# Pacing of the expert-weight loads over the eight rotating load semaphores in a fused gated cross-attention and top-2 MoE kernel

A Trainium2 kernel in raw Bass, reviewed for correctness before it was run.

## The reference

~~~python
import numpy as np
import jax
import jax.numpy as jnp
def _softmax(x, axis=-1):
    return jax.nn.softmax(x, axis=axis)
def _gelu(x):
    return jax.nn.gelu(x, approximate=True)
def _silu(x):
    return jax.nn.silu(x)
def _sigmoid(x):
    return jax.nn.sigmoid(x)
def _layernorm(x, axis=-1, eps=1e-05):
    m = jnp.mean(x, axis=axis, keepdims=True)
    v = jnp.var(x, axis=axis, keepdims=True)
    return (x - m) / jnp.sqrt(v + eps)
def _scatter_add(tgt, idx, src, axis=0):
    return tgt.at[idx].add(src)
def _segment_sum(src, seg, n):
    return jax.ops.segment_sum(src, seg, n)
kernel_name = 'mk_flamingo_gated_d1_seqx_r4_4e5f4d'
def setup_inputs(seed: int=0):
    np.random.seed(seed)
    _w = jnp.asarray
    def _rec_inputs():
        import jax
        import jax.numpy as jnp
        _rk = jax.random.key(seed)
        x = -0.000125 + 0.9999 * jax.random.normal(jax.random.fold_in(_rk, 1), (8, 256, 512), jnp.float32)
        _lenS = 256 - jax.random.randint(jax.random.fold_in(_rk, 7), (8,), 0, max(1, 256 // 4) + 1, jnp.int32)
        _lenS2 = 256 - jax.random.randint(jax.random.fold_in(_rk, 8), (8,), 0, max(1, 256 // 4) + 1, jnp.int32)
        _ctx_2048P = jax.random.normal(jax.random.fold_in(_rk, 11), (8, 16, 512), jnp.float32)
        _ctx_2048c = jax.random.dirichlet(jax.random.fold_in(_rk, 511), 0.3 * jnp.ones((16,), jnp.float32), (8, 256))
        _ctx_2048t = jnp.einsum('bsk,bkd->bsd', _ctx_2048c, _ctx_2048P)
        _ctx_2048t = _ctx_2048t * jax.lax.rsqrt(jnp.mean(jnp.square(_ctx_2048t)) + 1e-12) * 0.953939
        ctx_2048 = -0.000514642 + 1.00011 * (_ctx_2048t + 0.3 * jax.random.normal(jax.random.fold_in(_rk, 611), (8, 256, 512), jnp.float32))
        _validS = jnp.arange(256)[None, :] < _lenS[:, None]
        _validS2 = jnp.arange(256)[None, :] < _lenS2[:, None]
        _causal = jnp.tril(jnp.ones((256, 256), dtype=bool))
        mask_BxS2_bk0 = jnp.logical_not(jnp.broadcast_to(_validS2[:, :], (8, 256)))
        _g = jax.random.normal(jax.random.fold_in(_rk, 9001), (2, 1), jnp.float32)
        _g = jnp.sign(_g) * jnp.maximum(jnp.abs(_g), 1.0) + (_g == 0) * 1.0
        g_xattn = _g[0]
        g_ffn = _g[1]
        return (x, ctx_2048, mask_BxS2_bk0, g_xattn, g_ffn)
    x, ctx_2048, mask_BxS2_bk0, g_xattn, g_ffn = _rec_inputs()
    def _L0_xattn_setup():
        import jax, jax.numpy as jnp
        import numpy as np
        key = jax.random.key(seed)
        k1, k2, k3 = jax.random.split(key, 3)
        B, S, D, M = (8, 512, 512, 128)
        hidden_states = jax.random.normal(k1, (B, S, D), dtype=jnp.float32)
        memory_tokens = jax.random.normal(k2, (B, M, D), dtype=jnp.float32)
        memory_mask = jax.random.randint(k3, (B, M), 0, 2).astype(jnp.bool_)
        return {'hidden_states': hidden_states, 'memory_tokens': memory_tokens, 'memory_mask': memory_mask}
    _L0_xattn_all = _L0_xattn_setup()
    _L0_xattn_in = {k: v for k, v in _L0_xattn_all.items() if k in ()}
    del _L0_xattn_all
    def _L0_ffn_setup():
        import jax, jax.numpy as jnp
        import numpy as np
        HIDDEN = 512
        INTER = 192
        NUM_EXPERTS = 8
        TOP_K = 2
        BATCH, SEQ = (1, 512)
        key = jax.random.key(seed)
        k_x, k_r, k_g, k_u, k_d = jax.random.split(key, 5)
        sH = 1.0 / np.sqrt(HIDDEN)
        sI = 1.0 / np.sqrt(INTER)
        return {'x': jax.random.normal(k_x, (BATCH, SEQ, HIDDEN), dtype=jnp.float32), 'w_router': jax.random.normal(k_r, (NUM_EXPERTS, HIDDEN), dtype=jnp.float32) * sH, 'w_gate': jax.random.normal(k_g, (NUM_EXPERTS, INTER, HIDDEN), dtype=jnp.float32) * sH, 'w_up': jax.random.normal(k_u, (NUM_EXPERTS, INTER, HIDDEN), dtype=jnp.float32) * sH, 'w_down': jax.random.normal(k_d, (NUM_EXPERTS, HIDDEN, INTER), dtype=jnp.float32) * sI}
    _L0_ffn_all = _L0_ffn_setup()
    _L0_ffn_in = {k: v for k, v in _L0_ffn_all.items() if k in ('w_router', 'w_gate', 'w_up', 'w_down')}
    del _L0_ffn_all
    return {'x': x, 'ctx_2048': ctx_2048, 'mask_BxS2_bk0': mask_BxS2_bk0, 'g_xattn': g_xattn, 'g_ffn': g_ffn, 'L0_ffn_w_router': _L0_ffn_in['w_router'], 'L0_ffn_w_gate': _L0_ffn_in['w_gate'], 'L0_ffn_w_up': _L0_ffn_in['w_up'], 'L0_ffn_w_down': _L0_ffn_in['w_down']}
def reference(x, ctx_2048, mask_BxS2_bk0, g_xattn, g_ffn, L0_ffn_w_router, L0_ffn_w_gate, L0_ffn_w_up, L0_ffn_w_down):
    import jax
    import jax.numpy as jnp
    def _L0_xattn_ref(hidden_states, memory_tokens, memory_mask):
        import jax, jax.numpy as jnp
        import numpy as np
        B, S, D = hidden_states.shape
        scale = 1.0 / jnp.sqrt(jnp.asarray(D, hidden_states.dtype))
        scores = jnp.einsum('bsd,bmd->bsm', hidden_states, memory_tokens) * scale
        neg_inf = jnp.asarray(-1e+30, scores.dtype)
        scores = jnp.where(memory_mask[:, None, :], scores, neg_inf)
        attn = jax.nn.softmax(scores, axis=-1)
        readout = jnp.einsum('bsm,bmd->bsd', attn, memory_tokens)
        valid_b = jnp.any(memory_mask, axis=-1)
        out = jnp.where(valid_b[:, None, None], readout, jnp.zeros_like(readout))
        return out
    def _L0_ffn_ref(x, w_router, w_gate, w_up, w_down):
        import jax, jax.numpy as jnp
        import numpy as np
        HIDDEN = 512
        INTER = 192
        NUM_EXPERTS = 8
        TOP_K = 2
        BATCH, SEQ = (1, 512)
        B, S, H = x.shape
        T = B * S
        xt = x.reshape(T, H)
        probs = jax.nn.softmax(xt @ w_router.T, axis=-1)
        top_v, top_i = jax.lax.top_k(probs, TOP_K)
        top_v = top_v / jnp.sum(top_v, axis=-1, keepdims=True)
        comb = jnp.zeros((T, NUM_EXPERTS), dtype=xt.dtype)
        comb = comb.at[jnp.arange(T)[:, None], top_i].add(top_v)
        g = jnp.einsum('th,eih->tei', xt, w_gate)
        u = jnp.einsum('th,eih->tei', xt, w_up)
        act = jax.nn.silu(g) * u
        out = jnp.einsum('tei,ehi,te->th', act, w_down, comb)
        return out.reshape(B, S, H)
    x = x + jnp.tanh(g_xattn[0]) * _L0_xattn_ref(_layernorm(x, axis=-1), ctx_2048, mask_BxS2_bk0)
    x = x + jnp.tanh(g_ffn[0]) * _L0_ffn_ref(_layernorm(x, axis=-1), L0_ffn_w_router, L0_ffn_w_gate, L0_ffn_w_up, L0_ffn_w_down)
    return x
_drawn_inputs = setup_inputs
def setup_inputs(seed=0):
    import zlib
    import numpy as np
    out = dict(_drawn_inputs(seed))
    spreads = {}
    factors = {}
    for name, (base, spread) in spreads.items():
        noise = np.random.default_rng([zlib.crc32(name.encode()), seed]).standard_normal(out[name].shape)
        drawn = base * np.exp(spread * noise) if base else spread * noise
        out[name] = jnp.asarray(drawn.astype(out[name].dtype))
    for name, factor in factors.items():
        out[name] = (out[name] * factor).astype(out[name].dtype)
    return out
~~~

## The kernel before

This version failed with a semaphore race:

~~~text
SemaphoreRace: Activation (I-1581) waits for semaphore $114 s_ws0 >= 64, which can be met by SP (I-157) (incremented it to 64) and also by SP (I-174) (incremented it to 80): on hardware the wait may pass after either.
~~~

Parts that the change does not touch are left out, as marked.

~~~python
import concourse.bass as bass
from concourse import mybir
from concourse.alu_op_type import AluOpType as ALU
from contextlib import ExitStack, nullcontext
B, S, D = 8, 256, 512
T = B * S
E, I = 8, 192
NTK = 16
NT = 39
NTP = 40
NF = 2 * T // 128
KC = 4
DW = 520
NB = 5
ROWS = T + 128 * NB
NU = 5 * E
NST = 8
SPLIT = [0, 1, 1] + [2] * 15 + [1] * 4
NUA = NU - 4
HOLD = [3, 5, 7, 9]
NXT = 7
EPS = 1e-5
RB = 6
AHEAD = 12
SCALE = float(D) ** -0.5
def flamingo(nc, x, ctxn, ctxt, mask, gates, wr, wgu, wd1, wd2, cst, cstb, out):
# ... lines 27 to 31 left out
    ACT = mybir.ActivationFunctionType
    AX = mybir.AxisListType
    x2s = nc.dram_tensor("x2s", [ROWS, DW], fp32, kind="Internal").ap()
    ctx = ExitStack()
    with ctx:
        def sb(name, shape, dt=fp32, where=None):
            return (where or ctx).enter_context(nc.sbuf_tensor(name, shape, dt))
        def pb(name):
            return ctx.enter_context(nc.psum_tensor(name, [128, 512], fp32))
        def sem(name):
            return ctx.enter_context(nc.semaphore(name))
# ... lines 43 to 49 left out
        CS = sb("CS", [128, 525])
# ... lines 51 to 64 left out
        CB = sb("CB", [128, 272], bf16)
# ... lines 66 to 68 left out
        ebr = CB[:, 264:272]
        WR = sb("WR", [128, KC, E])
        rs1 = sb("rs1", [128, 16])
        rs2 = sb("rs2", [128, 16])
        nb1 = sb("nb1", [128, 16])
        nb2 = sb("nb2", [128, 16])
        mv1 = sb("mv1", [128, 16, 2])
        mv2 = sb("mv2", [128, 16, 2])
        st = sb("st", [128, 2, 6])
        nmx = sb("nmx", [128, 16])
        rsum = sb("rsum", [128, 16])
        rinv = sb("rinv", [128, 16])
        GB = sb("GB", [128, 10])
        comb = sb("comb", [128, 16, E])
        Rn = sb("Rn", [128, 9, E], bf16)
        Rt = sb("Rt", [128, E], bf16)
        MS = sb("MS", [128, 8, 2, E], bf16)
        IXI = sb("IXI", [128, NTP], i32)
        ER = sb("ER", [1, NTP], i32)
        TF = sb("TF", [1, 39])
        TW = sb("TW", [1, 39])
        TN = sb("TN", [1, 3], i32)
        LN = sb("LN", [1, 1], i32)
        lnf = sb("lnf", [1, 1])
        a = ExitStack()
        X = sb("X", [128, NXT, D], where=a)
        CT = sb("CT", [128, 2, KC, S], where=a)
        CX = sb("CX", [128, 2, 2, D], where=a)
        XL = sb("XL", [128, D], where=a)
        XLT = sb("XLT", [128, 2, KC, 128], where=a)
        P = sb("P", [128, 2, S], where=a)
        PT = sb("PT", [128, 2, 2, 128], where=a)
        Y2 = sb("Y2", [128, 2, D], where=a)
        Y2T = sb("Y2T", [128, KC, 128], where=a)
        WS = sb("WS", [128, 2, 512], where=a)
        TA = sb("TA", [128, 4, 128], f32r, where=a)
        TB = sb("TB", [128, 4, 128], f32r, where=a)
        Z = Y2[:].rearrange("p i d -> p (i d)")[:, 0:DW]
        mrow = sb("mrow", [B, S], mybir.dt.uint8, where=a)
        mbf = P[0:B, 0, :]
        mb = sb("mb", [128, S], bf16, where=a)
        gr = sb("gr", [B, 2], where=a)
        gt = sb("gt", [B, 2], where=a)
        va = sb("va", [B, 1], where=a)
        gv = sb("gv", [B, 10], where=a)
        mx = sb("mx", [128, 2, 8], where=a)
        ix = sb("ix", [128, 2, 8], u32, where=a)
        dd = sb("dd", [128, 2, 1], where=a)
        e2 = sb("e2", [128, 2, 1], where=a)
        den = sb("den", [128, 2, 1], where=a)
        cc = sb("cc", [128, 2, 2], where=a)
        OH = sb("OH", [128, 2, 2, E], where=a)
        pc = sb("pc", [128, 2, 2, E], where=a)
        pr = sb("pr", [128, 2, 2, E], where=a)
        sl = sb("sl", [128, 2, 2], where=a)
        Qi = sb("Qi", [128, 2, 2], i32, where=a)
        rr = sb("rr", [128, 2, 2], where=a)
        nti = sb("nti", [128, E], i32, where=a)
        ntf = sb("ntf", [128, E], where=a)
        pn = sb("pn", [128, 2, E], where=a)
        sv = sb("sv", [128, 2], where=a)
        bad = sb("bad", [128, 1], where=a)
        jq = sb("jq", [128, 1], where=a)
        sel = sb("sel", [128, NTP], where=a)
        selE = sb("selE", [128, NTP, E], bf16, where=a)
        eq8 = lte[:, 1, :]
        Tsb = sb("Tsb", [128, 128], where=a)
        zz = P[:, 0, 0:NTP]
        a.close()
        b_ = ExitStack()
        NX = 6
        XG = sb("XG", [128, NX, DW], where=b_)
        XTh = sb("XTh", [128, 2, KC, 128], f32r, where=b_)
        XTl = sb("XTl", [128, 2, KC, 128], f32r, where=b_)
        SG = sb("SG", [128, 2, I], where=b_)
        H = sb("H", [128, 2, 256], where=b_)
        HTh = sb("HTh", [128, 2, 2, 128], f32r, where=b_)
        HTl = sb("HTl", [128, 2, 2, 128], f32r, where=b_)
        EJ = sb("EJ", [128, NTP, E], where=b_)
        cj8 = sb("cj8", [128, 2, E], where=b_)
        cj = sb("cj", [128, 4], where=b_)
        YT = sb("YT", [128, NB, D], where=b_)
        b_.close()
        A0, A1, S0, S1, PO, PL, PC, PTB = [pb(n) for n in ("A0", "A1", "S0", "S1", "PO", "PL", "PC", "PTB")]
        SC = [S0, S1]
        def LG(b):
            return PL if b < B - 1 else A0
        s_c = sem("s_c")
        s_m = sem("s_m")
        s_cb2 = sem("s_cb2")
        s_x = [sem(f"s_xb{i}") for i in range(NXT)]
        s_ct = [sem(f"s_ct{i}") for i in range(2)]
        s_cx = [sem(f"s_cx{i}") for i in range(2)]
        s_ws = [sem(f"s_ws{i}") for i in range(NST)]
        s_z = sem("s_z")
        s_zd = sem("s_zd")
        s_d = sem("s_d")
        s_gt = sem("s_gt")
        s_gv = sem("s_gv")
        s_gb = sem("s_gb")
        s_gbc = sem("s_gbc")
        s_mb = sem("s_mb")
        s_st1 = sem("s_st1")
        s_rs1 = sem("s_rs1")
        s_xl = sem("s_xl")
        s_nb1 = sem("s_nb1")
        s_nb2 = sem("s_nb2")
        s_t1 = sem("s_t1")
        s_xt = sem("s_xt")
        s_sc = sem("s_sc")
        s_mx = sem("s_mx")
        s_ex = sem("s_ex")
        s_tp = sem("s_tp")
        s_pt = sem("s_pt")
        s_pv = sem("s_pv")
        s_x2 = sem("s_x2")
        s_st2 = sem("s_st2")
        s_rs2 = sem("s_rs2")
        s_y2 = sem("s_y2")
        s_t2 = sem("s_t2")
        s_y2t = sem("s_y2t")
        s_rt = sem("s_rt")
        s_lc = sem("s_lc")
        s_dd = sem("s_dd")
        s_e2 = sem("s_e2")
        s_ms = sem("s_ms")
        s_rn = sem("s_rn")
        s_ms0 = sem("s_ms0")
        s_cum = sem("s_cum")
        s_cr = sem("s_cr")
        s_cb = sem("s_cb")
        s_oh = sem("s_oh")
        s_tab = sem("s_tab")
        s_wh = sem("s_wh")
        s_wl = sem("s_wl")
        s_so = [sem(f"s_so{i}") for i in range(4)]
        s_sy = [sem(f"s_sy{i}") for i in range(2)]
        s_scb = sem("s_scb")
        s_cnt = sem("s_cnt")
        s_tsb = sem("s_tsb")
        s_sel = sem("s_sel")
        s_ixp = sem("s_ixp")
        s_ixi = sem("s_ixi")
        s_erp = sem("s_erp")
        s_er = sem("s_er")
        s_tn = sem("s_tn")
        s_ln = sem("s_ln")
        s_ejp = sem("s_ejp")
        s_ej = sem("s_ej")
        s_g = [sem(f"s_g{i}") for i in range(NX)]
        s_tx = sem("s_tx")
        s_xh = sem("s_xh")
        s_xlo = sem("s_xlo")
        s_gu = sem("s_gu")
        s_sg = sem("s_sg")
        s_h = sem("s_h")
        s_th = sem("s_th")
        s_hh = sem("s_hh")
        s_hl = sem("s_hl")
        s_dn = sem("s_dn")
        s_cj = sem("s_cj")
        s_y = sem("s_y")
        s_add = [sem(f"s_add{i}") for i in range(NB)]
        block = ctx.enter_context(nc.Block())
        def part(u):
            return u // 5, (u % 5 if u < NU - 5 else (u - 1) % 5)
        def wunit(u):
            e, n = part(u)
            if n < 3:
                c = slice(1536 * e + 512 * n, 1536 * e + 512 * n + 512)
                return wgu[3 * e + n], WGlf[:, c].bitcast(fp32), WGhf[:, c], WGlf[:, c]
            if n == 4:
                return wd2[e], WS[:, e % 2, :], WD2[:, e, :], WD2[64:128, e, :]
            return wd1[e], WD1l[:, e, :].bitcast(fp32), WD1h[:, e, :], WD1l[:, e, :]
        def units(s):
            return range(*[min(NUA, sum(SPLIT[:max(0, n)])) for n in (s, s + 1)])
        STEPS = NTK + 9
        def tiles_of(eng):
            eng.wait_ge(s_ln, 1)
            return eng.value_load(LN[0:1, 0:1], min_val=NF, max_val=NT)
        def lives(eng, n, j):
            return eng.If(n > j) if j >= NF else nullcontext()
        @block.sync
        def _(sp):
            def loadx(k):
                if k >= NXT:
                    sp.wait_ge(s_so[(k - NXT) % 4], 16 * ((k - NXT) // 4 + 1))
                    sp.wait_ge(s_y2, k - NXT + 1)
                sp.dma_start(X[:, k % NXT, :], x[k // 2][:, k % 2, :]).then_inc(s_x[k % NXT], 16)
            def loadct(b):
                if b >= 2:
                    sp.wait_ge(s_sc, 2 * (b - 1))
                sp.dma_start(CT[:, b % 2, :, :], ctxt[b]).then_inc(s_ct[b % 2], 16)
            def loadcx(b):
                if b >= 2:
                    sp.wait_ge(s_pv, 2 * (b - 1))
                sp.dma_start(CX[:, b % 2, :, :], ctxn[b]).then_inc(s_cx[b % 2], 16)
            def loadw(u):
                if part(u)[1] == 4 and u >= 10:
                    sp.wait_ge(s_wl, 5 * part(u)[0] - 5)
                sp.dma_start(wunit(u)[1], wunit(u)[0]).then_inc(s_ws[u % NST], 16)
            loadx(0)
            sp.dma_start(CS[:, :], cst).then_inc(s_c, 16)
            sp.dma_start(mrow[:], mask).then_inc(s_m, 16)
            sp.dma_start(gr[:, :], gates).then_inc(s_m, 16)
            sp.dma_start(CB[:, :], cstb).then_inc(s_cb2, 16)
            loadx(1)
            loadct(0)
            loadcx(0)
            loadx(2)
            sp.dma_start(WR[:, :, :], wr).then_inc(s_cb2, 16)
            loadx(3)
            loadct(1)
            loadcx(1)
            for u in units(1):
                loadw(u)
            for k in range(4, NXT):
                loadx(k)
            sp.wait_ge(s_z, 1)
            for i in range(NB):
                r = slice(T + 128 * i, T + 128 * i + 128)
                sp.dma_start(x2s[r, :], Z).then_inc(s_zd, 16)
                sp.dma_start(out[r, :], Z[:, 0:D]).then_inc(s_zd, 16)
            for s in range(STEPS + 2):
                if s % 2 == 1 and 2 <= (s + 1) // 2 < B:
                    loadct((s + 1) // 2)
                if s % 2 == 0 and 2 <= s // 2 < B:
                    loadcx(s // 2)
                if NXT <= s + 3 < NTK:
                    loadx(s + 3)
                for u in units(s + 2):
                    loadw(u)
                if s == NTK + 3:
                    for u in range(NUA, NU):
                        loadw(u)
                if s >= 9 and s % 2 == 1 and (s - 9) // 2 < B:
                    b = (s - 9) // 2
                    sp.wait_ge(s_cb, b + 1)
                    sp.dma_start(x2s[b * S:(b + 1) * S, D:DW].rearrange("(p i) d -> p i d", i=2),
                                 comb[:, 2 * b:2 * b + 2, :]).then_inc(s_scb, 16)
        @block.gpsimd
        def _(pool):
            pool.memset(Z, 0.0).then_inc(s_z, 1)
            pool.wait_ge(s_c, 16)
            last = [None]
            def settle():
                if last[0]:
                    pool.wait_ge(*last[0])
            def rstd(mv, k, rs, s_in, s_out):
                last[0] = (s_out, k + 1)
                pool.wait_ge(s_in, k + 1)
                pool.tensor_tensor(out=rs[:, k:k + 1], in0=mv[:, k, 1:2], in1=mhalf, op=ALU.pow).then_inc(s_out, 1)
            def lo(u):
                pool.wait_ge(s_wh, u + 1)
                _, raw, hi, low = wunit(u)
                half = part(u)[1] == 4
                p = slice(64, 128) if half else slice(0, 128)
                if half:
                    settle()
                pool.tensor_tensor(out=low, in0=raw[p], in1=hi[p].bitcast(fp32), op=ALU.subtract).then_inc(s_wl, 1)
                last[0] = (s_wl, u + 1)
                if half:
                    settle()
            rstd(mv1, 0, rs1, s_st1, s_rs1)
            rstd(mv1, 1, rs1, s_st1, s_rs1)
            for s in range(STEPS):
                if s != NTK + 2:
                    for u in units(s - 1)[0:1]:
                        lo(u)
                if 0 <= s - 3 < NTK:
                    rstd(mv2, s - 3, rs2, s_st2, s_rs2)
                for u in units(s - 1)[0 if s == NTK + 2 else 1:]:
                    lo(u)
                if s + 2 < NTK:
                    rstd(mv1, s + 2, rs1, s_st1, s_rs1)
            pool.wait_ge(s_ixi, 1)
            pool.wait_ge(s_zd, 32 * NB)
            pool.wait_ge(s_sy[0], 16 * 8)
            pool.wait_ge(s_sy[1], 16 * 8)
            pool.wait_ge(s_scb, 16 * 8)
            for i in range(4):
                pool.wait_ge(s_so[i], 16 * 4)
            def gather(j):
                if j >= NX:
                    pool.wait_ge(s_tx, j - NX + 1)
                    pool.wait_ge(s_cj, j - NX + 1)
                pool.indirect_dma_start(out=XG[:, j % NX, :], out_offset=None, in_=x2s,
                                        in_offset=bass.IndirectOffsetOnAxis(ap=IXI[:, j:j + 1], axis=0))\
                    .then_inc(s_g[j % NX], 16)
            def landed(n):
                for i in range(NB):
                    if (n + NB - 1 - i) // NB:
                        pool.wait_ge(s_add[i], 16 * ((n + NB - 1 - i) // NB))
            def fence(j):
                with pool.If((turns[(j - 1) // 13] & (1 << (j - 1) % 13)) != 0):
                    landed(j)
            for j in range(NX):
                gather(j)
            pool.wait_ge(s_tn, 1)
            turns = [pool.value_load(TN[0:1, g:g + 1], min_val=0, max_val=(1 << 13) - 1) for g in range(3)]
            live = tiles_of(pool)
            for j in range(NT):
                with lives(pool, live, j):
                    pool.wait_ge(s_y, j + 1)
                    if j:
                        fence(j)
                    pool.indirect_dma_start(out=out, out_offset=bass.IndirectOffsetOnAxis(ap=IXI[:, j:j + 1], axis=0),
                                            in_=YT[:, j % NB, :], in_offset=None, compute_op=ALU.add)\
                        .then_inc(s_add[j % NB], 16)
                    if j + NX < NT:
                        gather(j + NX)
                    if j in HOLD:
                        lo(NUA + HOLD.index(j))
            landed(NF)
            for j in range(NF, NT):
                with lives(pool, live, j):
                    pool.wait_ge(s_add[j % NB], 16 * (j // NB + 1))
            for j in range(NT - NX, NT):
                with lives(pool, live, j - NX):
                    pool.wait_ge(s_g[j % NX], 16 * (j // NX + 1))
        @block.scalar
        def _(act):
            def rows(to, k):
                return to[k // 2 * S:(k // 2 + 1) * S, :].rearrange("(p i) d -> p i d", i=2)[:, k % 2, :]
            def stores(s):
                k = s - 4
                if 0 <= k < NTK:
                    act.wait_ge(s_y2, k + 1)
                    act.dma_start(rows(x2s, k)[:, 0:D], Y2[:, k % 2, :]).then_inc(s_sy[k % 2], 16)
                k = s - 3
                if 0 <= k < NTK:
                    act.wait_ge(s_x2, k + 1)
                    act.dma_start(rows(out, k), X[:, k % NXT, :]).then_inc(s_so[k % 4], 16)
            act.wait_ge(s_m, 32)
            act.activation(gt[:, :], gr[:, :], ACT.Tanh).then_inc(s_gt, 1)
            def ev1(k):
                act.wait_ge(s_t1, k + 1)
                if k >= 2:
                    act.wait_ge(s_sc, k - 1)
                act.activation(XLT[:, k % 2, :, :], A0[:, :].rearrange("p (k c) -> p k c", k=KC), ACT.Copy)\
                    .then_inc(s_xt, 1)
            def exp(k):
                act.wait_ge(s_mx, k + 1)
                if k >= 2:
                    act.wait_ge(s_tp, k - 1)
                act.activation(P[:, k % 2, :], SC[k % 2][:, 0:S], ACT.Exp, bias=nmx[:, k:k + 1], scale=SCALE,
                               accum_out=rsum[:, k:k + 1]).then_inc(s_ex, 1)
            def evp(k):
                act.wait_ge(s_tp, k + 1)
                if k >= 2:
                    act.wait_ge(s_pv, k - 1)
                act.activation(PT[:, k % 2, :, :], SC[k % 2][:, 256:512].rearrange("p (k c) -> p k c", k=2),
                               ACT.Copy).then_inc(s_pt, 1)
            def ev2(k):
                act.wait_ge(s_t2, k + 1)
                if k >= 1:
                    act.wait_ge(s_rt, k)
                act.activation(Y2T[:, :, :], A1[:, :].rearrange("p (k c) -> p k c", k=KC), ACT.Copy)\
                    .then_inc(s_y2t, 1)
            def xln(k):
                act.wait_ge(s_nb1, k + 1)
                if k:
                    act.wait_ge(s_t1, k)
                act.activation(XL[:, :], X[:, k % NXT, :], ACT.Identity, bias=nb1[:, k:k + 1],
                               scale=rs1[:, k:k + 1]).then_inc(s_xl, 1)
            def x2ln(k):
                act.wait_ge(s_nb2, k + 1)
                if k == 0:
                    act.wait_ge(s_zd, 32 * NB)
                if k >= 2:
                    act.wait_ge(s_t2, k - 1)
                    act.wait_ge(s_sy[k % 2], 16 * (k // 2))
                act.activation(Y2[:, k % 2, :], X[:, k % NXT, :], ACT.Identity, bias=nb2[:, k:k + 1],
                               scale=rs2[:, k:k + 1]).then_inc(s_y2, 1)
            def hi(u):
                act.wait_ge(s_ws[u % NST], 16 * (u // NST + 1))
                act.activation(wunit(u)[2], wunit(u)[1], ACT.Copy).then_inc(s_wh, 1)
            xln(0)
            for s in range(STEPS):
                if 0 <= s - 4 < NTK:
                    ev2(s - 4)
                if s < NTK:
                    ev1(s)
                if s + 1 < NTK:
                    xln(s + 1)
                stores(s)
                if 0 <= s - 2 < NTK:
                    evp(s - 2)
                if s >= 7 and s % 2 == 1 and (s - 7) // 2 < B:
                    b = (s - 7) // 2
                    act.wait_ge(s_dd, b + 1)
                    if b:
                        act.wait_ge(s_cb, b)
                    act.activation(e2[:, :, :], dd[:, :, :], ACT.Exp).then_inc(s_e2, 1)
                if 0 <= s - 3 < NTK:
                    x2ln(s - 3)
                if 0 <= s - 1 < NTK:
                    exp(s - 1)
                for u in units(s):
                    hi(u)
            act.activation(rsum[:, 0:1], rinv[:, 0:1], ACT.Silu)
# ... lines 470 to 996 left out
def _consts():
# ... lines 998 to 1004 left out
    c[:, 272:304] = np.tile(np.arange(8), 4)[None, :]
# ... lines 1006 to 1016 left out
def kernel(**inputs):
# ... lines 1018 to 1047 left out
    for name, v in arrays.items():
        feed[f"in_{name}"] = v
        args.append(nc.dram_tensor(f"in_{name}", v.shape, mybir.dt.from_np(v.dtype), kind="ExternalInput").ap())
    args.append(nc.dram_tensor("out_0", (ROWS, D), mybir.dt.float32, kind="ExternalOutput").ap())
# ... lines 1052 to 1055 left out
~~~

## The change

Forty weight units stream in from HBM on the sync queue while the attention phase runs. Each is split into a rounded high part on ScalarE and a residual low part on GpSimd. Completion is tracked by eight semaphores used in rotation, so unit u shares its semaphore with unit u-8. The change has the sync engine wait until ScalarE has converted unit u-8 before it issues unit u, so each semaphore has at most one weight load outstanding and each threshold has one meaning.

~~~diff
--- before.py
+++ after.py
@@ -265,8 +265,10 @@
                 sp.dma_start(CX[:, b % 2, :, :], ctxn[b]).then_inc(s_cx[b % 2], 16)
             def loadw(u):
                 if part(u)[1] == 4 and u >= 10:
                     sp.wait_ge(s_wl, 5 * part(u)[0] - 5)
+                if u >= NST:
+                    sp.wait_ge(s_wh, u - NST + 1)
                 sp.dma_start(wunit(u)[1], wunit(u)[0]).then_inc(s_ws[u % NST], 16)
             loadx(0)
             sp.dma_start(CS[:, :], cst).then_inc(s_c, 16)
             sp.dma_start(mrow[:], mask).then_inc(s_m, 16)
~~~

## The check

The check is the build for the chip, then a run in the instruction-level simulator with its race detector on. The run must end, and the outputs must be finite and agree with the reference within bounds. The ways it can end:

A. it passes
B. a data race: two accesses to the same memory (SBUF, PSUM or DRAM) that nothing orders, a PSUM bank conflict among them
C. a semaphore race: a wait that different increments can meet, or an increment or clear that is not ordered with a wait and can change what the wait sees
D. deadlock or hang: instructions wait on each other for ever, whether the build finds the cycle, the simulator stops, or the run times out
E. NaN or inf turns up in an output or on the way
F. wrong values: finite, but they differ from the reference by more than the check allows
G. a read of memory that was never written or still holds another tile's data, or an access out of bounds
H. the build refuses the kernel: no space, an operand or instruction that the hardware rules do not allow, or a check of the builder such as low-precision accumulation
I. the chip stops the program with an error

## The review, before the run

**The earlier failure.** `s_ws0` serves units 0, 8, 16, 24 and 32, which raise it to 16, 32, 48, 64 and 80. `hi(24)` waits for 64. Unit 32 could be issued before that wait had passed, so its completions could help to meet it. The Trainium skill's DMA page describes the same hazard for two transfers in flight on one semaphore.

**Does the new wait close it?** `sp.wait_ge(s_wh, u - NST + 1)` passes once `hi(u-8)` has completed. `hi(u-8)` follows its own `s_ws` wait in ScalarE program order, so the next increment of that semaphore is issued only after the wait is over.
- `hi` runs in order 0 to 35 in the visible steps, so `s_wh >= n` means units 0 to n-1 are converted.
- The largest new threshold is 32, for unit 39, and it is met by visible phase-one conversions.
- The guard sits in `loadw`, so all 40 loads pass through it, the four held ones included.
- The thresholds are reached by increments from one in-order engine, and GpSimd already waits on the same counter in `lo`.

**Deadlock, the main risk of a new wait on an in-order queue.** `SPLIT` sums to 36, which equals `NUA`. `units(s)` is {2s-4, 2s-3} for s = 3..17, then one unit each for s = 18..21.
- SP step s, for s = 1..15, loads {2s, 2s+1}. From unit 8 on these need `hi(2s-8)` and `hi(2s-7)`, which ScalarE runs at step s-2 or earlier.
- ScalarE step s-2 converts units that SP loaded at step s-4. Its `xln(s-1)` needs an X row loaded at SP step s-4 or in the preamble. Its CT and CX blocks are also earlier loads.
- For s = 4..12, `loadx(s+3)` already waits for `s_y2 >= s-3`. That is ScalarE step s-1, later than the new requirement, so the new wait adds nothing there.
- In the tail, unit 32 (SP 16) needs `hi(24)` (ScalarE 14). Unit 35 (SP 19) needs `hi(27)` (ScalarE 15). Units 36 to 39 need up to `hi(31)` (ScalarE 17), loaded at SP 15.
- The `s_cb` waits come after the loads in their step. `comb` has a slot for each token tile, so nothing visible waits on `s_scb` before the phase change.

No cycle appears.

**WS reuse.** Unit 14 waits for `s_wl >= 5`, which is `lo(4)`, the previous reader of `WS[0]`. Unit 35 waits for 30, which is `lo(29)`. Each `lo` follows its `hi`, so both readers are finished. The other units have their own resident space. By the listed sizes, phase two ends at roughly 40 KB, inside PT and short of WS.

**Other rotating DMA semaphores.**
- `s_x`: the load waits for `s_y2` and `s_so`, so slot k-7 is finished. Safe.
- `s_so`: `loadx(k)` waits for store k-7, and store k-3 shares that semaphore. Store k-3 runs at ScalarE step k after `xln(k+1)`, which needs X(k+1), issued after `loadx(k)`. For k = 15, `ev1(15)` gives the order. Safe.
- `s_ct`, `s_cx`: gated by `s_sc` and `s_pv` of the previous user. Safe.
- `s_sy`: ScalarE itself waits in `x2ln` before the next store on the same semaphore. Safe.
- `s_zd`, `s_scb`, `s_m`: the visible waits are for the full totals 160, 128 and 32. Safe.
- `s_add`, `s_g`: the visible waits precede the next use of the slot or come at the end.

**Numerics and layout.** No operand, shape or arithmetic changes; only issue time moves.

**Least trust.** The held units 36 to 39 cross into phase two, where their `hi` calls and the PE waits are not shown. The earlier error may also have hidden a later fault in that phase, such as a fence or scatter-add ordering.

Chances: A 80%, B 5%, C 5%, D 4%, E 1%, F 3%, G 1%, H 1%, I 0%.

Forecast: A

## The result

The version passed the check. It also gave the right result on a Trainium2 chip.

## Why

**What failed before, counted out.** Unit u increments `s_ws[u % NST]`, so `s_ws0` serves units 0, 8, 16, 24 and 32 and goes to 16, 32, 48, 64 and 80. `hi` waits for `16 * (u // NST + 1)`, so the wait for 64 in the message is `hi(24)`. The increment to 80 is unit 32. The detector found unit 32's increment not ordered after that wait.

**Why the tail was exposed.** For s = 4..12, SP runs `loadx(s + 3)`, which waits for `s_y2 >= s - 3`. That is `x2ln(s - 4)`, in ScalarE step s-1. The units loaded in that SP step reuse the semaphores of units converted in ScalarE step s-2 or earlier, so those trips were already paced.

`loadx` stops after s = 12, and unit 32 is loaded at s = 16. The nearest visible SP waits before it are `s_pv >= 12` and unit 29's `s_wl >= 20` at s = 14, and `s_cb >= 4` at s = 15. Their ScalarE inputs, `evp(11)`, `hi(19)` and the `e2` of batch 3, lie in ScalarE step 13 or earlier. `hi(24)` is in step 14, and nothing visible orders it before unit 32.

**Why the new wait closes it.** The change adds these lines before the `dma_start`:

`if u >= NST:`
`sp.wait_ge(s_wh, u - NST + 1)`

Only `hi` increments `s_wh` in the printed code, in unit order on one in-order engine. Unit 32 therefore needs `s_wh >= 25`, which means `hi(24)` has completed and its own wait is over. The increment to 80 now comes after the wait for 64. The same holds for each of units 8 to 39, since every weight load goes through `loadw`.

**Why it does not deadlock.** In SP code order the new wait for unit u stands after the load of unit u-8. In ScalarE code order the conversion it needs also stands behind X rows that SP issued earlier. At SP step s = 8..15, for example, `hi(2s-8)` and `hi(2s-7)` run in ScalarE step s-2, and SP issued those units in step s-4.

The four held loads at s = 19 need at most `s_wh >= 32`. That is `hi(31)` in ScalarE step 17, whose load is at SP step 15. The run ended, which agrees with this count.

**Staging in `WS`.** Each unit with part 4 from u = 10 on also waits for `s_wl` at `5 * part(u)[0] - 5`. Unit 14 waits for 5, which is `lo(4)`, the last reader of that half of `WS`. Unit 35 waits for 30, which is `lo(29)`. The change leaves this wait in place.

**Small slips that would break it (not run).**
- With `u - NST` as threshold, unit 32 would need only `hi(23)`, and the wait in `hi(24)` could still be open. The race would be back.
- With the wait after the `dma_start`, the increment could again come before the reader's wait.
- With a threshold of u+1, SP would wait for `hi(u)` ahead of the load that `hi(u)` needs, and neither would move.

**What the evidence does not settle.** The failing message names one semaphore. The printed lines also show no order for some other late units, such as unit 26 after `hi(18)`. Whether those were races too is not shown. The two results fit the new wait as the cure, since it is the only difference between the versions.

## On a chip

The values of a simulator pass come from one simulated timing; the race detector checks order besides. On a chip, by the Trainium skill's "DMA: Bandwidth & Descriptors", up to 16 DMA engines finish independently, and two transfers in flight on one semaphore can meet a threshold early. Here the version also gave the right result on a Trainium2 chip, and the order rests on the code's `s_wh` wait rather than on timing.

## The review in hindsight

The review was right. The deciding step was "`hi(u-8)` follows its own `s_ws` wait in ScalarE program order, so the next increment of that semaphore is issued only after the wait is over". That turns the detector's complaint into an order. The second was the cycle count by step, with units 32, 35 and 36 to 39 worked out in numbers, which closed the deadlock suspicion that a new wait on an in-order queue brings.

One thing could have gone further. It observed that for s = 4..12 "the new wait adds nothing there", but did not draw the conclusion that the pacing by `loadx` ends at s = 12. That leaves unit 32, loaded at s = 16, with no visible order after `hi(24)`, which is the pair in the message. It would have tied the fix to the reported failure more tightly, without changing the forecast.

## What to carry to other kernels

When DMA semaphores are used in rotation, one sufficient check is that each new increment is issued only after every reader's wait for the previous one has passed, on every trip. Pay special attention to the tail, where other loads that paced the queue by chance have stopped. A wait for u - N + 1, placed before the `dma_start`, gives this order when its counter is raised by the reader alone, once per unit, in unit order and after the reader's own wait. Check the reuse of the buffer separately where it has another reader, as `WS` has here. After adding such a wait to an in-order queue, count by step that what it waits for needs only loads already issued.
